# A change to a kernel

A Trainium2 kernel in Tile for eight cores. Each change is traced through the code before it is run; then its result is given, and at the end why.

## The inputs

From the reference program:

~~~python
kernel_name = 'mk_flamingo_gated_d1_seqx_r8_480754'
~~~

The reference program's inputs, by name, type and shape, before any split over the cores:

~~~text
x: bfloat16 [2, 256, 128]
ctx_1024: bfloat16 [2, 512, 128]
g_xattn: bfloat16 [1]
g_ffn: bfloat16 [1]
L0_xattn_Wq1: bfloat16 [128, 512]
L0_xattn_Wk1: bfloat16 [128, 512]
L0_xattn_Wv1: bfloat16 [128, 512]
L0_xattn_Wk2: bfloat16 [128, 512]
L0_xattn_Wv2: bfloat16 [128, 512]
L0_xattn_Wo: bfloat16 [512, 128]
L0_xattn_bo: bfloat16 [128]
L0_ffn_gate_w: bfloat16 [128, 8]
L0_ffn_gate_b: bfloat16 [8]
L0_ffn_w1: bfloat16 [8, 128, 512]
L0_ffn_b1: bfloat16 [8, 512]
L0_ffn_w2: bfloat16 [8, 512, 128]
L0_ffn_b2: bfloat16 [8, 128]
L0_ffn_ws1: bfloat16 [128, 512]
L0_ffn_bs1: bfloat16 [512]
L0_ffn_ws2: bfloat16 [512, 128]
L0_ffn_bs2: bfloat16 [128]
~~~

## The kernel

This version passes the check below. Lines that stand in the diff are not repeated here, as marked.

~~~python
import concourse.bass as bass
import concourse.tile as tile
from concourse import mybir
from concourse.libnrt import ArmIdentity
from concourse.kernels.custom_comms.operand import DstId, get_peer_info, remote_transfer
F32 = mybir.dt.float32
BF16 = mybir.dt.bfloat16
ALU = mybir.AluOpType
ACTF = mybir.ActivationFunctionType
AX = mybir.AxisListType
NARM = 256
PA_OF = {}
for _k in range(NARM):
    _a = ArmIdentity(_k, n=NARM)
    PA_OF[_k // 128, _a.logical] = _a.pa
def half_mask(mask, t):
    bits = [k for k in range(16) if mask >> k & 1]
    return sum(1 << k for k in bits[t::2])
def input_shard_spec():
    return {"x": ("core_a", None, None), "ctx_1024": ("core_a", None, None)}
def kernel(tc, ins, outs):
    nc = tc.nc
    out = outs[0]
    x, ctx = ins["x"], ins["ctx_1024"]
    W = lambda n: ins["L0_xattn_" + n]
    Fw = lambda n: ins["L0_ffn_" + n]
    with tc.sbuf_pool(name="sb", bufs=1) as sb, tc.psum_pool(name="ps", bufs=1) as ps, tc.manual_schedule():
        cnt = [0]
        def T(shape, dt, name):
            cnt[0] += 1
            return sb.tile(shape, dt, name=f"{name}_{cnt[0]}")
        def P(k, shape, dt=F32):
            cnt[0] += 1
            return ps.tile(shape, dt, name=f"p{cnt[0]}", tag=f"b{k}")
        xk = T([128, 2, 128], BF16, "xk")
        cx = T([128, 4, 128], BF16, "cx")
        wq = T([128, 512], BF16, "wq")
        wk1 = T([128, 512], BF16, "wk1")
        wk2 = T([128, 512], BF16, "wk2")
        wv1 = T([128, 512], BF16, "wv1")
        wv2 = T([128, 512], BF16, "wv2")
        wo = T([128, 4, 128], BF16, "wo")
        xr = T([64, 128], BF16, "xr")
        gg = T([128, 2], BF16, "gg")
        bo = T([64, 128], BF16, "bo")
        gw = T([128, 8], BF16, "gw")
        gb = T([128, 8], BF16, "gb")
        b1 = T([128, 512], BF16, "b1")
        b2 = T([128, 128], BF16, "b2")
        w1 = T([128, 9, 512], BF16, "w1")
        w2 = T([128, 9, 4, 128], BF16, "w2")
        nc.sync.dma_start(out=xk[:], in_=x[0, :, :].rearrange("(t p) d -> p t d", p=128))
        nc.scalar.dma_start(out=wk1[:], in_=W("Wk1")[:, :])
        nc.sync.dma_start(out=wk2[:], in_=W("Wk2")[:, :])
        nc.scalar.dma_start(out=cx[:], in_=ctx[0, :, :].rearrange("(p t) d -> p t d", t=4))
        nc.sync.dma_start(out=wq[:], in_=W("Wq1")[:, :])
        nc.sync.dma_start(out=wv1[:], in_=W("Wv1")[:, :])
        nc.sync.dma_start(out=wv2[:], in_=W("Wv2")[:, :])
        nc.sync.dma_start(out=w1[:, 0:8, :], in_=Fw("w1")[:, :, :].rearrange("e d h -> d e h"))
        nc.sync.dma_start(out=w1[:, 8, :], in_=Fw("ws1")[:, :])
        nc.sync.dma_start(out=w2[:, 8, :, :], in_=Fw("ws2")[:, :].rearrange("(p c) d -> p c d", c=4))
        nc.sync.dma_start(out=w2[:, 0:8, :, :], in_=Fw("w2")[:, :, :].rearrange("e (p c) d -> p e c d", c=4))
        zz = T([128, 128], BF16, "zz")
        nc.gpsimd.memset(zz[:], 0.0)
        ident = T([128, 128], BF16, "ident")
# ... lines 66 to 133 stand in the diff
                nc.tensor.matmul(pw[:, 0:cols], lhsT=zz[:], rhs=zz[:, 0:1].to_broadcast([128, cols]), start=True, stop=True)
        def tpe(k, src, n):
            p = P(k, [128, n, 128], BF16)
            for i in range(n):
                nc.tensor.transpose(p[:, i, :], src(i), ident[:])
            return p
# ... lines 140 to 212 stand in the diff
        safe = [False]
        units = [(0, (0, 1)), (0, (2, 3)), (0, (4, 5)), (1, (0, 1, 2)), (1, (3, 4, 5)), (2, (0, 1, 2)), (2, (3, 4, 5))]
        def gcols(g):
            i0, n = GR[g]
            return slice(i0 * 128, (i0 + n) * 128)
# ... lines 218 to 238 stand in the diff
                                     start=c == 0 and ii == 0, stop=c == 5 and ii == n - 1)
        def xmm(k):
            g, cs = units[k]
            if cs[0] == 0:
                pX[g] = P((3, 4, 3)[g], [128, 2, 128 * GR[g][1]])
            for c in cs:
                nc.tensor.matmul(pX[g][:, 0 if c < 2 else 1, :], lhsT=keysN[c], rhs=pe[g][:, c, :],
                                 start=c in (0, 2), stop=c in (1, 5))
        def xcopy(g, s, eng):
            (nc.scalar.copy if eng == "a" else nc.vector.tensor_copy)(out=X[g][:, s, :], in_=pX[g][:, s, :])
# ... lines 249 to 266 stand in the diff
                        nc.tensor.matmul(pO[g][:, ii, :], lhsT=wvz[:, s, hh, i0 + ii, :, :].rearrange("p h d -> p (h d)"),
                                         rhs=X[g][:, s, (2 * ii + hh) * 64:(2 * ii + hh + 1) * 64],
                                         start=s == 0 and ii == 0 and hh == 0, stop=s == 1 and ii == n - 1 and hh == 1)
        def onorm(g):
            i0, n = GR[g]
# ... lines 272 to 369 stand in the diff
            nc.vector.tensor_copy(out=lg[:], in_=pG[:])
            nb = T([128, 1], F32, "nb")
# ... lines 372 to 381 stand in the diff
            sel = T([128, 8], F32, "sel")
# ... lines 383 to 411 stand in the diff
        with tc.If(ok < 512):
            safe[0] = True
            for i in range(4):
                mx = T([128, 3], F32, "mx")
                for s, keys in enumerate((xnT, cxT)):
                    p = P(s, [128, 256 * (1 + s)])
                    nc.tensor.matmul(p[:], lhsT=Q[:, s, i * 128:(i + 1) * 128], rhs=keys[:].rearrange("p a b -> p (a b)"), start=True, stop=True)
                    nc.vector.reduce_max(out=mx[:, s:s + 1], in_=p[:], axis=AX.X)
                nc.vector.tensor_scalar(out=mx[:, 2:3], in0=mx[:, 0:1], scalar1=mx[:, 1:2], scalar2=-1.0, op0=ALU.max, op1=ALU.mult)
                nc.vector.tensor_scalar(out=dgm[:, i, :], in0=ident[:], scalar1=mx[:, 2:3], scalar2=None, op0=ALU.mult)
            run()
        with tc.collective(replica_groups=[list(range(8))], shared_outs=[every[:]], sems=1) as cc:
            (recv,) = cc.sems
            for arm in tc.SwitchCoreId([mybir.EngineType.Pool], n=NARM):
                r = arm.logical % 8
                base = arm.logical - r
                dst = PA_OF[arm.node_id_4, base]
                info = get_peer_info(arm.pa, dst)
                cc.remote_dma_fused([
                    remote_transfer(dst_ids=[DstId(rid=info.peer_routing_id, pnc=info.peer_pid)],
                                    dma_engine_mask=half_mask(info.peer_dma_mask, t), remote_sem=recv.sem,
                                    src=y[32 * t:32 * t + 32, :], dst=every[:, r, t, :])
                    for t in range(2)])
                if r == 0:
                    total = sum(bin(get_peer_info(PA_OF[arm.node_id_4, base + k], dst).peer_dma_mask).count("1") for k in range(8))
                    cc.wait_inc(recv, total, acquire=[every[:]])
        nc.sync.dma_start(out=out[:, :, :].rearrange("b s d -> (b s) d").rearrange("(r u t) f -> u r (t f)", r=8, t=2), in_=every[:].rearrange("u r t f -> u r (t f)"))
~~~

## The check

Each version is built for the chip and then run in the instruction-level simulator with its race detector on. The run must end, and the outputs must be finite and agree with the reference within bounds. A version can fail by a data race, a semaphore race, a deadlock, NaN or inf, wrong values, a read of memory that it has not written, or a refusal by the build. The simulator fills memory that was never written with NaN and refuses most reads of bytes that still belong to an earlier tile. Tile gives a tile its slot at its first write; tiles of one tag take their slots in the order in which the code first writes them, while other ready work may be reordered; a deadlock over slots is found when the kernel is built. The race detector takes semaphore waits and drains, with what follows from them, as order. Queue order serves between TensorE's matmuls and transposes, except in the row-tile case below; on another engine it does not order a compute instruction's write after an earlier compute instruction's read, whatever the distance. It also counts as data races, when nothing orders them, two engines on one PSUM bank and 32-partition quadrant, reads included; two matmuls from different row tiles of one tiling mode into one bank and quadrant; and two Pool instructions in which different Q7 cores both read or both write the same 16 partitions, the cores being counted from each operand's start partition. A wait on an engine's compute instruction covers its earlier compute instructions. Most reads of SBUF or PSUM bytes last written under another tensor's name are refused, padding included.

## Change 1, to the kernel above

~~~diff
--- before.py
+++ after.py
@@ -66,68 +66,18 @@
         nc.gpsimd.memset(ident[:], 0.0)
         nc.gpsimd.affine_select(out=ident[:], in_=ident[:], compare_op=ALU.not_equal, fill=1.0,
                                 base=0, pattern=[[-1, 128]], channel_multiplier=1)
-        nc.gpsimd.memset(b2[:], 0.0)
-        nc.gpsimd.memset(gb[:], 0.0)
+        junk = T([128, 1], F32, "junk")
+        nc.scalar.preload_act_table_set("natural_log_exp_and_others")
         jv = nc.vector.partition_id() % 4
+        qz = T([128, 4, 2, 64], BF16, "qz")
+        for hh in range(2):
+            nc.vector.memset(qz[64 * (1 - hh):64 * (2 - hh), :, hh, :], 0.0)
         eps = T([128, 1], F32, "eps")
         nc.vector.memset(eps[:], 1e-5)
-        nc.vector.memset(b1[:], 0.0)
-        wkz = [[T([128, 4, 128], BF16, f"wkz{s}{hh}") for hh in range(2)] for s in range(2)]
-        for s in range(2):
-            for hh in range(2):
-                (nc.vector if s == 0 else nc.gpsimd).memset(wkz[s][hh][64 * (1 - hh):64 * (2 - hh), :, :], 0.0)
         onec = T([128, 1], BF16, "onec")
         nc.vector.memset(onec[:], 1.0)
         nc.gpsimd.dma_start(out=gg[:, 0:1], in_=ins["g_xattn"][:].partition_broadcast(128))
         nc.gpsimd.dma_start(out=gg[:, 1:2], in_=ins["g_ffn"][:].partition_broadcast(128))
-        nc.gpsimd.dma_start(out=wo[:], in_=W("Wo")[:, :].rearrange("(i p) d -> p i d", p=128))
-        nc.gpsimd.dma_start(out=bo[:], in_=W("bo")[:].partition_broadcast(64))
-        wvz = T([128, 2, 2, 4, 2, 64], BF16, "wvz")
-        for hh in range(2):
-            for s in range(2):
-                nc.gpsimd.memset(wvz[:, s, hh, :, 1 - hh, :], 0.0)
-        for s, wv in enumerate((wv1, wv2)):
-            for hh in range(2):
-                nc.gpsimd.tensor_copy(out=wvz[:, s, hh, :, hh, :], in_=wv[:].rearrange("p (i h d) -> p i h d", i=4, h=2)[:, :, hh, :])
-        blk = T([128, 128], F32, "blk")
-        nc.gpsimd.memset(blk[:], 0.0)
-        nc.gpsimd.memset(blk[0:64, 0:64], 1.0)
-        nc.gpsimd.memset(blk[64:128, 64:128], 1.0)
-        id2 = T([128, 128], F32, "id2")
-        nc.gpsimd.memset(id2[:, 64:128], 0.0)
-        nc.gpsimd.tensor_tensor(out=id2[:, 0:64], in0=ident[:, 0:64], in1=ident[:, 64:128], op=ALU.add)
-        O = T([128, 4, 128], BF16, "O")
-        nc.gpsimd.memset(O[:, :, 64:128], 0.0)
-        nc.gpsimd.dma_start(out=b1[0:8, :], in_=Fw("b1")[:, :])
-        nc.gpsimd.dma_start(out=b1[8:9, :], in_=Fw("bs1")[:].unsqueeze(0))
-        jg = nc.gpsimd.partition_id() % 4
-        nc.gpsimd.dma_start(out=xr[:], in_=x[0, bass.ds(jg * 64, 64), :].rearrange("(u t) d -> t u d", t=2))
-        nc.gpsimd.dma_start(out=gw[:], in_=Fw("gate_w")[:, :])
-        nc.gpsimd.dma_start(out=gb[0:1, :], in_=Fw("gate_b")[:].unsqueeze(0))
-        nc.gpsimd.dma_start(out=b2[0:8, :], in_=Fw("b2")[:, :])
-        nc.gpsimd.dma_start(out=b2[8:9, :], in_=Fw("bs2")[:].unsqueeze(0))
-        IND = T([128, 10, 64], BF16, "IND")
-        nc.gpsimd.tensor_copy(out=IND[:, 0, :], in_=ident[:, 8:9].to_broadcast([128, 64]))
-        nc.gpsimd.tensor_copy(out=IND[:, 1:9, :], in_=ident[:, 0:8].unsqueeze(2).to_broadcast([128, 8, 64]))
-        nc.gpsimd.memset(IND[:, 9, :], 0.0)
-        xn2 = T([128, 128], BF16, "xn2")
-        nc.gpsimd.memset(xn2[:], 0.0)
-        onef = T([128, 128], F32, "onef")
-        nc.gpsimd.memset(onef[:], 1.0)
-        allo = T([128, 128], BF16, "allo")
-        nc.gpsimd.memset(allo[:], 1.0)
-        iot = T([128, 8], F32, "iot")
-        nc.gpsimd.iota(iot[:], pattern=[[1, 8]], base=0, channel_multiplier=0, allow_small_or_imprecise_dtypes=True)
-        mhalf = T([64, 1], F32, "mhalf")
-        nc.gpsimd.memset(mhalf[:], -0.5)
-        hs = [T([128, 2 if u < 4 else 1, 9, 64], BF16, f"h{u}") for u in range(5)]
-        for u in range(5):
-            for k in range(2 if u < 4 else 1):
-                nc.gpsimd.memset(hs[u][:, k, 0:9:2, :], 0.0)
-        every = T([32, 8, 2, 128], BF16, "every")
-        nc.gpsimd.memset(every[:], 0.0)
-        junk = T([128, 1], F32, "junk")
-        nc.scalar.activation(out=junk[:], in_=eps[:], func=ACTF.Sqrt)
         pw = P(4, [128, 512])
         def warm(n, cols=512):
             for _ in range(n):
@@ -140,73 +90,122 @@
         warm(6)
         st = T([128, 2, 6], F32, "st")
         mv = T([128, 2, 2], F32, "mv")
+        rs = T([128, 2], F32, "rs")
+        lv = T([128, 2], F32, "lv")
+        xn = T([128, 2, 128], BF16, "xn")
         for t in range(2):
             nc.vector.bn_stats(out=st[:, t, :], in_=xk[:, t, :])
-        for t in range(2):
             nc.vector.bn_aggr(out=mv[:, t, :], in_=st[:, t, :])
-        sd = T([128, 2], F32, "sd")
-        nc.scalar.activation(out=sd[:], in_=mv[:, :, 1], func=ACTF.Sqrt, bias=eps[:])
-        rs = T([128, 2], F32, "rs")
-        nc.vector.reciprocal(out=rs[:], in_=sd[:])
-        xn = T([128, 2, 128], BF16, "xn")
+            nc.scalar.activation(out=lv[:, t:t + 1], in_=mv[:, t, 1:2], func=ACTF.Ln, bias=eps[:])
+            nc.scalar.activation(out=rs[:, t:t + 1], in_=lv[:, t:t + 1], func=ACTF.Exp, scale=-0.5)
         for t in range(2):
             nc.vector.tensor_scalar(out=xn[:, t, :], in0=xk[:, t, :], scalar1=mv[:, t, 0:1], scalar2=rs[:, t:t + 1],
                                     op0=ALU.subtract, op1=ALU.mult)
+        nc.gpsimd.dma_start(out=wo[:], in_=W("Wo")[:, :].rearrange("(i p) d -> p i d", p=128))
+        nc.gpsimd.dma_start(out=bo[:], in_=W("bo")[:].partition_broadcast(64))
+        wvz = T([128, 2, 2, 4, 2, 64], BF16, "wvz")
+        for hh in range(2):
+            for s in range(2):
+                nc.gpsimd.memset(wvz[:, s, hh, :, 1 - hh, :], 0.0)
+        for s, wv in enumerate((wv1, wv2)):
+            for hh in range(2):
+                nc.gpsimd.tensor_copy(out=wvz[:, s, hh, :, hh, :], in_=wv[:].rearrange("p (i h d) -> p i h d", i=4, h=2)[:, :, hh, :])
+        blk = T([128, 128], BF16, "blk")
+        nc.gpsimd.memset(blk[:], 0.0)
+        nc.gpsimd.memset(blk[0:64, 0:64], 1.0)
+        nc.gpsimd.memset(blk[64:128, 64:128], 1.0)
+        id2 = T([128, 64], F32, "id2")
+        nc.gpsimd.tensor_tensor(out=id2[:], in0=ident[:, 0:64], in1=ident[:, 64:128], op=ALU.add)
+        O = T([128, 4, 128], BF16, "O")
+        nc.gpsimd.memset(O[:, :, 64:128], 0.0)
+        nc.gpsimd.memset(b1[:], 0.0)
+        nc.gpsimd.memset(gb[:], 0.0)
+        nc.gpsimd.memset(b2[:], 0.0)
+        nc.gpsimd.dma_start(out=b1[0:8, :], in_=Fw("b1")[:, :])
+        nc.gpsimd.dma_start(out=b1[8:9, :], in_=Fw("bs1")[:].unsqueeze(0))
+        jg = nc.gpsimd.partition_id() % 4
+        nc.gpsimd.dma_start(out=xr[:], in_=x[0, bass.ds(jg * 64, 64), :].rearrange("(u t) d -> t u d", t=2))
+        nc.gpsimd.dma_start(out=gw[:], in_=Fw("gate_w")[:, :])
+        nc.gpsimd.dma_start(out=gb[0:1, :], in_=Fw("gate_b")[:].unsqueeze(0))
+        nc.gpsimd.dma_start(out=b2[0:8, :], in_=Fw("b2")[:, :])
+        nc.gpsimd.dma_start(out=b2[8:9, :], in_=Fw("bs2")[:].unsqueeze(0))
+        IND = T([128, 9, 64], BF16, "IND")
+        nc.gpsimd.tensor_copy(out=IND[:, 0, :], in_=ident[:, 8:9].to_broadcast([128, 64]))
+        nc.gpsimd.tensor_copy(out=IND[:, 1:9, :], in_=ident[:, 0:8].unsqueeze(2).to_broadcast([128, 8, 64]))
+        xn2 = T([128, 128], BF16, "xn2")
+        nc.gpsimd.memset(xn2[:], 0.0)
+        zT = T([128, 128], BF16, "zT")
+        nc.gpsimd.memset(zT[:, 64:128], 0.0)
+        comb = T([128, 128], BF16, "comb")
+        nc.gpsimd.memset(comb[:], 0.0)
+        combT = T([128, 128], BF16, "combT")
+        nc.gpsimd.memset(combT[:, 64:128], 0.0)
+        onef = T([128, 128], F32, "onef")
+        nc.gpsimd.memset(onef[:], 1.0)
+        allo = T([128, 128], BF16, "allo")
+        nc.gpsimd.memset(allo[:], 1.0)
+        iot = T([128, 8], F32, "iot")
+        nc.gpsimd.iota(iot[:], pattern=[[1, 8]], base=0, channel_multiplier=0, allow_small_or_imprecise_dtypes=True)
+        M = [T([128, 3, 64], BF16, f"M{u}") for u in range(5)]
+        for u in range(5):
+            nc.gpsimd.memset(M[u][:, (1 if u == 0 else 2):3, :], 0.0)
+        every = T([32, 8, 2, 128], BF16, "every")
+        nc.gpsimd.memset(every[:], 0.0)
         cxT = T([128, 4, 128], BF16, "cxT")
         xnT = T([128, 2, 128], BF16, "xnT")
         xqT = T([128, 2, 32], BF16, "xqT")
-        qT = T([128, 4, 64], BF16, "qT")
+        wkT = [T([128, 4, 128], BF16, f"wkT{s}") for s in range(2)]
         p1 = tpe(0, lambda i: wk1[:, i * 128:(i + 1) * 128], 4)
         p2 = tpe(1, lambda i: wk2[:, i * 128:(i + 1) * 128], 4)
         p4 = tpe(3, lambda i: xn[:, i, :], 2)
+        nc.scalar.copy(out=wkT[0][:], in_=p1[:])
+        nc.scalar.copy(out=wkT[1][:], in_=p2[:])
+        nc.vector.tensor_copy(out=xqT[:], in_=p4[:].rearrange("p a b -> p (a b)")[:, bass.ds(jv * 64, 64)].rearrange("p (u t) -> p t u", t=2))
+        p3 = tpe(2, lambda i: cx[:, i, :], 4)
+        Q = T([128, 2, 512], BF16, "Q")
+        pQ = [P(6 + s, [128, 4, 2, 64]) for s in range(2)]
         half = lambda hh: slice(64 * hh, 64 * hh + 64)
-        nc.vector.tensor_copy(out=wkz[0][0][half(0), :, :], in_=p1[half(0), :, :])
-        nc.vector.tensor_copy(out=xqT[:], in_=p4[:].rearrange("p a b -> p (a b)")[:, bass.ds(jv * 64, 64)].rearrange("p (u t) -> p t u", t=2))
-        nc.vector.tensor_copy(out=wkz[0][1][half(1), :, :], in_=p1[half(1), :, :])
+        pq = []
+        for b in range(2):
+            p = P((5, 0)[b], [128, 2, 64])
+            for ii in range(2):
+                i = 2 * b + ii
+                nc.tensor.matmul(p[:, ii, :], lhsT=wq[:, i * 128:(i + 1) * 128], rhs=xqT[:].rearrange("p t u -> p (t u)"),
+                                 start=True, stop=True)
+            pq.append(p)
         for hh in range(2):
-            nc.scalar.copy(out=wkz[1][hh][half(hh), :, :], in_=p2[half(hh), :, :])
-        p3 = tpe(2, lambda i: cx[:, i, :], 4)
-        warm(1, 128)
-        pq = P(5, [128, 4, 64])
-        for i in range(4):
-            nc.tensor.matmul(pq[:, i, :], lhsT=wq[:, i * 128:(i + 1) * 128], rhs=xqT[:].rearrange("p t u -> p (t u)"),
-                             start=True, stop=True)
-        warm(4, 128)
-        nc.vector.tensor_scalar(out=qT[:], in0=pq[:], scalar1=0.125, scalar2=None, op0=ALU.mult)
+            nc.vector.tensor_scalar(out=qz[half(hh), 0:2, hh, :], in0=pq[0][half(hh), :, :], scalar1=0.125, scalar2=None, op0=ALU.mult)
+            nc.scalar.activation(out=qz[half(hh), 2:4, hh, :], in_=pq[1][half(hh), :, :], func=ACTF.Copy, scale=0.125)
+        warm(3, 128)
         nc.vector.tensor_copy(out=xnT[:], in_=p4[:])
         nc.scalar.copy(out=cxT[:], in_=p3[:])
-        Q = T([128, 2, 512], BF16, "Q")
-        pQ = []
-        for s in range(2):
-            p = P(6 + s, [128, 4, 2, 64])
-            for hh in range(2):
-                for i in range(4):
-                    nc.tensor.matmul(p[:, i, hh, :], lhsT=wkz[s][hh][:, i, :], rhs=qT[:, i, :], start=True, stop=True)
-            pQ.append(p[:].rearrange("p i h n -> p (i h n)"))
-        warm(2, 128)
-        nc.scalar.activation(out=junk[:], in_=eps[:], func=ACTF.Exp)
-        for cols in (slice(0, 256), slice(256, 512)):
+        for b in range(2):
             for s in range(2):
-                nc.vector.tensor_copy(out=Q[:, s, cols], in_=pQ[s][:, cols])
+                for i in (2 * b, 2 * b + 1):
+                    nc.tensor.matmul(pQ[s][:, i, :, :], lhsT=wkT[s][:, i, :], rhs=qz[:, i, :, :], start=True, stop=True)
+        for b in range(2):
+            for s in range(2):
+                (nc.vector.tensor_copy if s == 0 else nc.scalar.copy)(
+                    out=Q[:, s, 256 * b:256 * b + 256], in_=pQ[s][:, 2 * b:2 * b + 2, :, :].rearrange("p i h n -> p (i h n)"))
         eg = T([128, 2], F32, "eg")
         tgf = T([128, 2], F32, "tgf")
         tg, tf = tgf[:, 0:1], tgf[:, 1:2]
         tfh = T([128, 1], F32, "tfh")
-        cbp = T([128, 3], F32, "cbp")
         xrb = T([64, 128], F32, "xrb")
         def gates():
             nc.vector.tensor_scalar(out=eg[:], in0=eg[:], scalar1=1.0, scalar2=None, op0=ALU.add)
             nc.vector.reciprocal(out=eg[:], in_=eg[:])
             nc.vector.tensor_scalar(out=tgf[:], in0=eg[:], scalar1=2.0, scalar2=-1.0, op0=ALU.mult, op1=ALU.add)
-            nc.vector.tensor_copy(out=cbp[0:64, 0:1], in_=tf[0:64, :])
+            nc.vector.tensor_copy(out=comb[:, 8:9], in_=tf)
             nc.vector.tensor_scalar(out=tfh[:], in0=tf, scalar1=0.5, scalar2=None, op0=ALU.mult)
+            nc.vector.scalar_tensor_tensor(out=xrb[:], in0=bo[:], scalar=tg[0:64, :], in1=xr[:], op0=ALU.mult, op1=ALU.add)
         keysT = [xnT[:, 0, :], xnT[:, 1, :]] + [cxT[:, t, :] for t in range(4)]
         keysN = [xn[:, 0, :], xn[:, 1, :]] + [cx[:, t, :] for t in range(4)]
         GR = ((0, 2), (2, 1), (3, 1))
         pe = [T([128, 6, 128 * n], BF16, f"pe{g}") for g, (_, n) in enumerate(GR)]
         X = [T([128, 2, 128 * n], BF16, f"X{g}") for g, (_, n) in enumerate(GR)]
         rc = T([128, 4], F32, "rc")
-        dg = T([128, 4, 64], F32, "dg")
+        dg = T([128, 4, 64], BF16, "dg")
         rl = T([128, 4, 64], F32, "rl")
         pX, pO, pL, pB, pSs, pR = {}, {}, {}, {}, {}, {}
         dgm = T([128, 4, 128], BF16, "dgm")
@@ -218,21 +217,19 @@
         def smm(k):
             g, cs = units[k]
             n = 128 * GR[g][1]
-            pS = P(k % 3, [128, len(cs), n])
+            pS = P((0, 1, 2, 4, 0, 1, 2)[k], [128, len(cs), n])
             for z, c in enumerate(cs):
                 nc.tensor.matmul(pS[:, z, :], lhsT=keysT[c], rhs=Q[:, 0 if c < 2 else 1, gcols(g)], start=z == 0, stop=False if safe[0] else z == len(cs) - 1)
                 if safe[0]:
                     i0, m = GR[g]
                     nc.tensor.matmul(pS[:, z, :], lhsT=allo[:], rhs=dgm[:, i0:i0 + m, :], start=False, stop=z == len(cs) - 1)
             pSs[k] = pS
-        def expo(k):
-            g, cs = units[k]
             nc.scalar.activation(out=pe[g][:, cs[0]:cs[-1] + 1, :], in_=pSs[k][:], func=ACTF.Exp)
         def lmm(k):
             g, cs = units[k]
             n = GR[g][1]
             if cs[0] == 0:
-                pL[g] = P(5, [128, n])
+                pL[g] = P((5, 6, 7)[g], [128, n])
             for c in cs:
                 for ii in range(n):
                     nc.tensor.matmul(pL[g][:, ii:ii + 1], lhsT=pe[g][:, c, ii * 128:(ii + 1) * 128], rhs=onec[:],
@@ -249,18 +246,18 @@
         def recip(g):
             i0, n = GR[g]
             nc.vector.reciprocal(out=rc[:, i0:i0 + n], in_=pL[g][:])
-            nc.vector.tensor_tensor(out=dg[:, i0:i0 + n, :], in0=id2[:, 0:64].unsqueeze(1).to_broadcast([128, n, 64]),
+            nc.vector.tensor_tensor(out=dg[:, i0:i0 + n, :], in0=id2[:].unsqueeze(1).to_broadcast([128, n, 64]),
                                     in1=rc[:, i0:i0 + n].unsqueeze(2).to_broadcast([128, n, 64]), op=ALU.mult)
         def bmm(g):
             i0, n = GR[g]
-            pB[g] = P((1, 2, 0)[g], [128, n, 64])
+            pB[g] = P((0, 2, 6)[g], [128, n, 64])
             nc.tensor.matmul(pB[g][:], lhsT=blk[:], rhs=dg[:, i0:i0 + n, :], start=True, stop=True)
         def rlcopy(g, eng):
             i0, n = GR[g]
             (nc.scalar.copy if eng == "a" else nc.vector.tensor_copy)(out=rl[:, i0:i0 + n, :], in_=pB[g][:])
         def omm(g):
             i0, n = GR[g]
-            pO[g] = P((6, 1, 6)[g], [128, n, 64])
+            pO[g] = P((1, 0, 1)[g], [128, n, 64])
             for s in range(2):
                 for ii in range(n):
                     for hh in range(2):
@@ -272,98 +269,98 @@
             nc.vector.tensor_tensor(out=O[:, i0:i0 + n, 0:64], in0=pO[g][:], in1=rl[:, i0:i0 + n, :], op=ALU.mult)
         def rmm(g):
             i0, n = GR[g]
+            if g == 0:
+                pR[0] = P(5, [128, 128])
             for i in range(i0, i0 + n):
                 nc.tensor.matmul(pR[0][:], lhsT=O[:, i, :], rhs=wo[:, i, :], start=i == 0, stop=i == 3)
         y = T([64, 128], BF16, "y")
         flag = T([1, 1], mybir.dt.int32, "flag")
+        pwd = {}
         def warm(n, cols=512):
             for _ in range(n):
                 nc.tensor.matmul(pwd[0][:, 0:cols], lhsT=zz[:], rhs=zz[:, 0:1].to_broadcast([128, cols]), start=True, stop=True)
-        pwd = {}
         def run():
-            pR[0] = P(7, [128, 128])
-            smm(0); smm(1); smm(2)
+            if safe[0]:
+                nc.scalar.preload_act_table_set("natural_log_exp_and_others")
             if not safe[0]:
                 nc.scalar.activation(out=eg[:], in_=gg[:], func=ACTF.Exp, scale=-2.0)
-            expo(0); expo(1); expo(2)
-            smm(3); expo(3); xmm(0); lmm(0); xcopy(0, 0, "v")
-            smm(4); expo(4); xmm(1); lmm(1)
+            smm(0); smm(1); smm(2); smm(3)
             if not safe[0]:
                 gates()
-            smm(5); expo(5); lmm(2); xmm(2); recip(0); xcopy(0, 1, "v")
-            smm(6); expo(6); bmm(0); rlcopy(0, "v"); xmm(3); lmm(3); lmm(4); xmm(4); xcopy(1, 0, "v"); recip(1); omm(0)
-            xcopy(1, 1, "a"); onorm(0)
-            lmm(5); lmm(6); xmm(5); xmm(6); bmm(1); recip(2)
-            rlcopy(1, "a"); xcopy(2, 0, "a"); xcopy(2, 1, "a")
-            omm(1); onorm(1)
+            lmm(0); xmm(0); xcopy(0, 0, "v")
+            smm(4); lmm(1); xmm(1)
+            smm(5); lmm(2); recip(0); xmm(2); xcopy(0, 1, "v")
+            smm(6); lmm(3); xmm(3); xcopy(1, 0, "v")
+            bmm(0); rlcopy(0, "v")
+            lmm(4); recip(1); xmm(4); xcopy(1, 1, "v")
+            omm(0); onorm(0)
+            lmm(5); xmm(5); xcopy(2, 0, "v")
+            bmm(1); rlcopy(1, "a"); omm(1); onorm(1)
+            lmm(6); recip(2); xmm(6); xcopy(2, 1, "a")
+            rmm(0)
             bmm(2); rlcopy(2, "a"); omm(2); onorm(2)
-            nc.scalar.activation(out=junk[:], in_=eps[:], func=ACTF.Sqrt)
-            rmm(0); rmm(1)
-            pwd[0] = P(4, [128, 512])
-            warm(1, 256); rmm(2)
-            nc.vector.scalar_tensor_tensor(out=xrb[:], in0=bo[:], scalar=tg[0:64, :], in1=xr[:], op0=ALU.mult, op1=ALU.add)
+            rmm(1); rmm(2)
             x2 = T([64, 128], F32, "x2")
             nc.vector.scalar_tensor_tensor(out=x2[:], in0=pR[0][0:64, :], scalar=tg[0:64, :], in1=xrb[:], op0=ALU.mult, op1=ALU.add)
-            order = [8, 0, 1, 2, 3, 4, 5, 6, 7]
+            order = [(8,), (0, 1), (2, 3), (4, 5), (6, 7)]
             b1v = b1[:].rearrange("k (p c) -> k c p", c=4)
             pH = []
-            for u in range(5):
-                m = 2 if u < 4 else 1
+            for u, es in enumerate(order):
+                m = len(es)
+                j = 0 if u == 0 else es[0] + 1
                 p = P(u, [128, m, 4, 64])
                 for c in range(4):
-                    nc.tensor.matmul(p[:, :, c, :], lhsT=b1v[:, c, :], rhs=IND[:, 2 * u:2 * u + m, :],
-                                     start=c == 0, stop=False)
+                    nc.tensor.matmul(p[:, :, c, :], lhsT=b1v[:, c, :], rhs=IND[:, j:j + m, :], start=c == 0, stop=False)
                 pH.append(p)
             st2 = T([64, 6], F32, "st2")
             mv2 = T([64, 2], F32, "mv2")
+            rs2 = T([64, 1], F32, "rs2")
             nc.vector.bn_stats(out=st2[:], in_=x2[:])
             nc.vector.bn_aggr(out=mv2[:], in_=st2[:])
-            sd2 = T([64, 1], F32, "sd2")
-            nc.scalar.activation(out=sd2[:], in_=mv2[:, 1:2], func=ACTF.Sqrt, bias=eps[0:64, :])
+            lv2 = T([64, 1], F32, "lv2")
+            nc.scalar.activation(out=lv2[:], in_=mv2[:, 1:2], func=ACTF.Ln, bias=eps[0:64, :])
+            nc.scalar.activation(out=rs2[:], in_=lv2[:], func=ACTF.Exp, scale=-0.5)
             nc.scalar.activation(out=junk[:], in_=eps[:], func=ACTF.Gelu)
+            cl = T([128, 4], F32, "cl")
             if not safe[0]:
-                cl = T([128, 4], F32, "cl")
                 nc.vector.tensor_scalar(out=cl[:], in0=rc[:], scalar1=1e-15, scalar2=1e15, op0=ALU.max, op1=ALU.min)
                 nc.vector.tensor_tensor(out=cl[:], in0=cl[:], in1=rc[:], op=ALU.is_equal)
-            rs2 = T([64, 1], F32, "rs2")
-            nc.vector.reciprocal(out=rs2[:], in_=sd2[:])
             nc.vector.tensor_scalar(out=xn2[0:64, :], in0=x2[:], scalar1=mv2[:, 0:1], scalar2=rs2[:], op0=ALU.subtract, op1=ALU.mult)
             pwd[0] = P(6, [128, 512])
-            warm(5, 256)
+            warm(3, 256)
             if not safe[0]:
-                pF = P(7, [128, 4])
+                pF = P(6, [128, 4])
                 nc.tensor.matmul(pF[:], lhsT=onef[:], rhs=cl[:], start=True, stop=True)
-            pT = P(5, [128, 128])
-            nc.tensor.matmul(pT[:], lhsT=xn2[:], rhs=ident[:, 0:64].unsqueeze(1).to_broadcast([128, 2, 64]), start=True, stop=True)
-            zT = T([128, 128], BF16, "zT")
-            nc.vector.tensor_copy(out=zT[:], in_=pT[:])
+            pT = P(7, [128, 64])
+            nc.tensor.matmul(pT[:], lhsT=xn2[:], rhs=ident[:, 0:64], start=True, stop=True)
+            nc.vector.tensor_copy(out=zT[:, 0:64], in_=pT[:])
             if not safe[0]:
                 with nc.allow_low_precision(reason="integer counts up to 512 are exact"):
                     nc.vector.tensor_reduce(out=flag[:], in_=pF[0:1, :], axis=AX.X, op=ALU.add)
-            warm(2, 256)
-            pG = P(6, [128, 8])
             def f1(u):
-                m = 2 if u < 4 else 1
-                for k in range(m):
-                    w1v = w1[:, order[2 * u + k], :].rearrange("d (p c) -> d c p", c=4)
+                for k, e in enumerate(order[u]):
+                    w1v = w1[:, e, :].rearrange("d (p c) -> d c p", c=4)
                     for c in range(4):
                         nc.tensor.matmul(pH[u][:, k, c, :], lhsT=w1v[:, c, :], rhs=zT[:, 0:64], start=False,
-                                         stop=c == 3 and k == m - 1)
-            def gelu(u):
-                nc.scalar.activation(out=hs[u][:, :, 1:9:2, :], in_=pH[u][:], func=ACTF.Gelu)
-            def f2(u, ks, bank):
-                p = P(bank, [128, 128])
-                n = 2 * u + ks[0]
-                nc.tensor.matmul(p[:], lhsT=IND[:, n:n + 2, :].rearrange("p a b -> p (a b)"), rhs=b2[:], start=True, stop=False)
-                for z, k in enumerate(ks):
+                                         stop=c == 3 and k == len(order[u]) - 1)
+            hs = [T([128, len(es), 4, 64], BF16, f"h{u}") for u, es in enumerate(order)]
+            def gelu(u, ks=slice(0, 2)):
+                ks = slice(ks.start, min(ks.stop, len(order[u])))
+                nc.scalar.activation(out=hs[u][:, ks, :, :], in_=pH[u][:, ks, :, :], func=ACTF.Gelu)
+            pY = {}
+            def f2(u, ks=(0, 1)):
+                es = order[u]
+                if ks[0] == 0:
+                    pY[u] = P((0, 1, 2, 3, 5)[u], [128, len(es), 64])
+                for k in ks[:len(es)]:
                     for c in range(4):
-                        b0 = 2 * c + 1 - z
-                        nc.tensor.matmul(p[:], lhsT=hs[u][:, k, b0:b0 + 2, :].rearrange("p a b -> p (a b)"),
-                                         rhs=w2[:, order[2 * u + k], c, :], start=False, stop=c == 3 and z == len(ks) - 1)
-                return p
+                        nc.tensor.matmul(pY[u][:, k, :], lhsT=w2[:, es[k], c, :], rhs=hs[u][:, k, c, :],
+                                         start=k == 0 and c == 0, stop=c == 3 and k == len(es) - 1)
+            pG = P(6, [128, 8])
             nc.tensor.matmul(pG[:], lhsT=ident[:, 0:1].to_broadcast([128, 128]), rhs=gb[:], start=True, stop=False)
             nc.tensor.matmul(pG[:], lhsT=zT[:], rhs=gw[:], start=False, stop=True)
             f1(0); gelu(0)
+            f1(1)
             m8 = T([128, 8], F32, "m8")
             nc.vector.max(out=m8[:], in_=pG[:])
             lg = T([128, 8], F32, "lg")
@@ -372,10 +369,9 @@
             nc.vector.tensor_scalar(out=nb[:], in0=m8[:, 0:1], scalar1=m8[:, 1:2], scalar2=-0.5, op0=ALU.add, op1=ALU.mult)
             i8 = T([128, 8], mybir.dt.uint32, "i8")
             nc.vector.max_index(out=i8[:], in_max=m8[:], in_values=lg[:])
-            f1(1); f1(2)
             th = T([128, 8], F32, "th")
             nc.scalar.activation(out=th[:], in_=lg[:], func=ACTF.Tanh, bias=nb[:])
-            gelu(1); gelu(2)
+            gelu(1)
             mk = T([128, 2, 8], F32, "mk")
             nc.vector.tensor_tensor(out=mk[:], in0=iot[:].unsqueeze(1).to_broadcast([128, 2, 8]),
                                     in1=i8[:, 0:2].unsqueeze(2).to_broadcast([128, 2, 8]), op=ALU.is_equal)
@@ -383,29 +379,44 @@
             nc.vector.tensor_tensor(out=sel[:], in0=mk[:, 0, :], in1=mk[:, 1, :], op=ALU.add)
             sg = T([128, 8], F32, "sg")
             nc.vector.tensor_scalar(out=sg[:], in0=th[:], scalar1=1.0, scalar2=tfh[:], op0=ALU.add, op1=ALU.mult)
-            nc.vector.tensor_tensor(out=cbp[64:128, 0:3], in0=sg[64:128, 0:6:2], in1=sel[64:128, 0:6:2], op=ALU.mult)
-            nc.vector.tensor_tensor(out=cbp[0:64, 1:3], in0=sg[0:64, 1:5:2], in1=sel[0:64, 1:5:2], op=ALU.mult)
-            cbs = T([64, 3], F32, "cbs")
-            nc.vector.tensor_tensor(out=cbs[:], in0=sg[0:64, 5:8], in1=sel[0:64, 5:8], op=ALU.mult)
-            pY0 = f2(0, (0, 1), 7)
-            acc = [T([128, 128], F32, f"acc{u}") for u in range(3)]
-            nc.vector.tensor_scalar(out=acc[0][:], in0=pY0[:], scalar1=cbp[:, 0:1], scalar2=None, op0=ALU.mult)
-            f1(3); gelu(3)
-            pY1 = f2(1, (0, 1), 5)
-            nc.vector.scalar_tensor_tensor(out=acc[1][:], in0=pY1[:], scalar=cbp[:, 1:2], in1=acc[0][:], op0=ALU.mult, op1=ALU.add)
-            f1(4); gelu(4)
-            pY2 = f2(2, (0, 1), 0)
-            nc.vector.scalar_tensor_tensor(out=acc[2][:], in0=pY2[:], scalar=cbp[:, 2:3], in1=acc[1][:], op0=ALU.mult, op1=ALU.add)
-            p5 = f2(3, (0,), 7)
-            p6 = f2(3, (1,), 5)
-            p7 = f2(4, (0,), 2)
-            pS = P(1, [128, 128])
-            nc.tensor.matmul(pS[:], lhsT=id2[:], rhs=acc[2][:], start=True, stop=True)
-            z = [T([64, 128], F32, f"z{k}") for k in range(3)]
-            nc.vector.scalar_tensor_tensor(out=z[0][:], in0=p5[0:64, :], scalar=cbs[:, 0:1], in1=x2[:], op0=ALU.mult, op1=ALU.add)
-            nc.vector.scalar_tensor_tensor(out=z[1][:], in0=p6[0:64, :], scalar=cbs[:, 1:2], in1=z[0][:], op0=ALU.mult, op1=ALU.add)
-            nc.vector.tensor_tensor(out=z[2][:], in0=pS[0:64, :], in1=z[1][:], op=ALU.add)
-            nc.vector.scalar_tensor_tensor(out=y[:], in0=p7[0:64, :], scalar=cbs[:, 2:3], in1=z[2][:], op0=ALU.mult, op1=ALU.add)
+            nc.vector.tensor_tensor(out=comb[:, 0:8], in0=sg[:], in1=sel[:], op=ALU.mult)
+            f1(2); gelu(2)
+            f1(3); f1(4)
+            Cb = T([128, 8, 64], F32, "Cb")
+            pC = []
+            for b in range(2):
+                p = P((5, 7)[b], [128, 4, 64])
+                for k in range(4):
+                    nc.tensor.matmul(p[:, k, :], lhsT=comb[:, 4 * b + k:4 * b + k + 1].to_broadcast([128, 128]), rhs=ident[:, 0:64],
+                                     start=k == 0, stop=k == 3)
+                pC.append(p)
+            pCT = P(6, [128, 64])
+            nc.tensor.matmul(pCT[:], lhsT=comb[:], rhs=ident[:, 0:64], start=True, stop=True)
+            f2(0)
+            for b in range(2):
+                nc.vector.tensor_copy(out=Cb[:, 4 * b:4 * b + 4, :], in_=pC[b][:])
+            nc.vector.tensor_copy(out=combT[:, 0:64], in_=pCT[:])
+            nc.vector.tensor_scalar(out=M[0][:, 0, :], in0=pY[0][:, 0, :], scalar1=tf, scalar2=None, op0=ALU.mult)
+            gelu(3); gelu(4, slice(0, 1)); gelu(4, slice(1, 2))
+            pZ = P(7, [128, 128])
+            def mm(u, ks=slice(0, 2)):
+                e = order[u][ks.start]
+                n = ks.stop - ks.start
+                nc.vector.tensor_tensor(out=M[u][:, ks, :], in0=pY[u][:, ks, :], in1=Cb[:, e:e + n, :], op=ALU.mult)
+            def zmm(u, k):
+                nc.tensor.matmul(pZ[:], lhsT=M[u][:, k:k + 2, :].rearrange("p a b -> p (a b)"), rhs=ident[:], start=False,
+                                 stop=u == 4 and k == 1)
+            f2(1); mm(1)
+            nc.tensor.matmul(pZ[:], lhsT=combT[:], rhs=b2[:], start=True, stop=False)
+            zmm(0, 0)
+            f2(2); mm(2)
+            zmm(1, 0); zmm(1, 1)
+            f2(3); mm(3)
+            zmm(2, 0); zmm(2, 1)
+            f2(4, (0,)); f2(4, (1,)); mm(4)
+            zmm(3, 0); zmm(3, 1)
+            zmm(4, 0); zmm(4, 1)
+            nc.vector.tensor_tensor(out=y[:], in0=pZ[0:64, :], in1=x2[:], op=ALU.add)
         run()
         ok = nc.values_load(flag[0:1, 0:1], engines=[mybir.EngineType.PE, mybir.EngineType.Activation, mybir.EngineType.DVE],
                             min_val=0, max_val=1024)
~~~

### Trace

1. Hunks in order.
   - Setup: the b2, gb and b1 memsets move. `wkz` goes. `junk`, `qz` and an activation-table preload arrive.
   - Layer norm: Sqrt plus reciprocal becomes Ln then Exp(-0.5·).
   - Pool constants move later: `blk` becomes BF16, `id2` becomes [128,64], `IND` has 9 slots, and `zT`, `comb`, `combT`, `M` are new.
   - Q path: `wkT`, zero-padded `qz`, `pq` in banks 5 and 0, `pQ` in 6 and 7.
   - `gates()` writes `comb[:, 8:9]` and `xrb`; `dg` becomes BF16.
   - Attention: the exponential joins `smm`; banks change for smm, pL, pB, pO and pR; `run()` is reordered.
   - FFN: token-column outputs `pY`, weights `Cb`, products `M`, sum `pZ`.

2. Q path. `qz` is zeroed on partitions `64 * (1 - hh):64 * (2 - hh)` of column hh: partitions 64-127 for hh=0, 0-63 for hh=1. The scaled writes fill `half(hh)` of the same column: i=0,1 by VectorE, i=2,3 by ScalarE. All four quarters are written. `wkT[s]` is the transpose of wk, [head dim, i, d], so `pQ[s][:, i, :, :]` equals wk times q for head hh only, as the removed `wkz` gave. Columns run (i h n), and `256 * b` selects i = 2b, 2b+1. Values agree.

3. Does `pq[1]` in bank 0 block? Bank 0 held `p1`, whose only reader is `nc.scalar.copy(out=wkT[0][:], in_=p1[:])`, which needs nothing from `pq`. No cycle. Each pQ matmul has `start=True` on its own 128 columns. The Trainium skill's PSUM page says such a start clears bits over the bank and leaves data; nothing accumulates there. The copies of half b=0 follow all matmuls in code, and dependencies are kept by bank, so TensorE does not write beside the read.

4. Normalisation. lv = ln(var + 1e-5), rs = exp(-0.5·lv), which is 1/sqrt(var + eps). `eps` is memset on VectorE before. The named set holds both exp and ln according to the ScalarE page. All columns of `rs` and `lv` used are written.

5. Attention banks, first run:
   - bank 0: pq1, smm0, smm4, pB0, pO1
   - bank 1: p2, smm1, smm5, pO0, pO2
   - bank 2: p3, smm2, smm6, pB1
   - bank 3: p4, pX0, pX2
   - bank 4: pw, smm3, pX1
   - bank 5: pq0, pL0, pR
   - bank 6: pQ0, pL1, pB2
   - bank 7: pQ1, pL2

   Does a first write come ahead of an earlier tile's last access? smm4 waits for the exponential of smm0, issued long before. pX1 in bank 4 waits for the exponential of smm3. pO1 waits for `rlcopy(0, "v")`, which follows bmm(0). pR waits for recip(0). pB2 waits for recip(1). pX2 waits for `xcopy(0, 1, "v")`. Each releasing instruction precedes on its own queue and needs only earlier matmuls. No deadlock.

6. Accumulation. In xmm(0) c=0 starts slot 0 and c=1 finishes it. In xmm(1) c=2 starts slot 1, clearing the bank's bits, yet slot 0 has no further adds. For g=1, xmm(3) does c=0,1,2 and xmm(4) adds c=3,4,5 onto set bits. rmm(0) starts at i=0; rmm(1) and rmm(2) add in bank 5, which no other tile enters meanwhile.

7. Does BF16 `dg` lose too much? `blk` times a diagonal picks one term, so the cost is one bf16 rounding of 1/L. `pe`, `X` and `O` are already BF16. `gates()` takes `bo` and `xr` from Pool-queue DMAs that depend on no VectorE result of `run()`. In the safe rerun `xrb`, `comb[:, 8:9]` and `tfh` persist.

8. FFN entry. pH takes banks 0-4 after pO1, pO2, pB1, pX2 and pX1, all read earlier in code. The last m=2 unit is 2·4·64·4 = 2048 bytes, one bank. IND indices: u=0 j=0 (row 8), u=1 j=1:3, u=4 j=7:9, inside 9 slots. Bank 6 goes pB2, pwd, pF, pG, pCT; bank 7 goes pL2, pT, pC1, pZ. pF's reader is the flag reduction, issued before pG's first matmul. pCT waits for the readers of pG, which produced `comb`. No cycle.

9. Unwritten bytes? `zT[:, 64:128]` and `combT[:, 64:128]` are Pool zeros and the copies fill 0:64. Rows 64-127 of pG hold gate_b, so `comb` there is finite, and `ident[:, 0:64]` multiplies it by zero. `M[0]` slots 1:3 and `M[1..4]` slot 2 are zeros, and the products fill the rest. In the safe rerun `cl` is created and neither written nor read.

10. Combination. `pY[u][:, k, :]` is [d, token]. `Cb[:, e, n]` = comb[n, e]. With e=0, n=2 for u=1 and e=6 for u=4, `Cb[:, 6:8, :]` fits. zmm(1,0) takes M slots 0:2: pZ rows 0-63 get expert 0, rows 64-127 expert 1, unused. zmm(1,1) takes slots 1:3: rows 0-63 get expert 1. zmm(0,0) gives the shared expert scaled by `tf`. The first pZ matmul has `start=True` and adds bias rows 0-8 through `combT`; row 8 carries tf for bs2. The last, u=4 and k=1, stops. Only rows 0-63 are read.

11. FFN slots: pY0 to pY3 reuse banks 0-3 after the matching gelu. ScalarE runs gelu(0), tanh, gelu(1), gelu(2), gelu(3) and the two gelu(4), with inputs all from earlier matmuls. pY4 in bank 5 waits for the `Cb` copy of pC0. f2(4,(0,)) starts and f2(4,(1,)) overwrites cleared columns. This closes too.

12. Operand legality: 2-byte SBUF matmul pairs throughout, except F32 `onef` with F32 `cl`. Pool touches no PSUM. VectorE takes one PSUM input each time. The added If content is on TensorE, ScalarE and VectorE, engines that load `ok`.

13. Weighing: no fault was found. The riskiest new access is the pZ read through shifted slots of `M`, closed by `nc.gpsimd.memset(M[u][:, (1 if u == 0 else 2):3, :], 0.0)`. Residual doubt lies in rounding of `comb` and `M`, and in the preload call. The forecast is a pass.

Verdict before the run: it passes the check (chance of passing: 84 in 100).

### Result

The version passed the check.

## Why change 1 passed

A near version was refused by the build:

~~~text
AssertionError: tensor_scalar on nc.gpsimd: op0=add and op1=pow must each be one of bypass, add, subtract, mult, max, min, is_equal, is_gt, is_ge, is_le, is_lt, the Pool engine's TENSOR_SCALAR op set (neuron-cc: NCC_IXCG966 "Instruction engine check failed (Pool)"; a bit-vector op pair is a Vector-engine-only form there, NCC_IBIR766). not_equal and the bit-vector ops run on nc.vector.tensor_scalar; divide, pow, mod and abs_max on neither engine's tensor_scalar
~~~

From that version to this one (the hunks that bear on the fault; 3 others are left out):

~~~diff
--- before.py
+++ after.py
@@ -68,9 +68,11 @@
                                 base=0, pattern=[[-1, 128]], channel_multiplier=1)
         junk = T([128, 1], F32, "junk")
-        nc.scalar.activation(out=junk[:], in_=zz[:, 0:1], func=ACTF.Exp)
+        nc.scalar.preload_act_table_set("natural_log_exp_and_others")
         jv = nc.vector.partition_id() % 4
         qz = T([128, 4, 2, 64], BF16, "qz")
         for hh in range(2):
             nc.vector.memset(qz[64 * (1 - hh):64 * (2 - hh), :, hh, :], 0.0)
+        eps = T([128, 1], F32, "eps")
+        nc.vector.memset(eps[:], 1e-5)
         onec = T([128, 1], BF16, "onec")
         nc.vector.memset(onec[:], 1.0)
@@ -90,9 +92,11 @@
         mv = T([128, 2, 2], F32, "mv")
         rs = T([128, 2], F32, "rs")
+        lv = T([128, 2], F32, "lv")
         xn = T([128, 2, 128], BF16, "xn")
         for t in range(2):
             nc.vector.bn_stats(out=st[:, t, :], in_=xk[:, t, :])
             nc.vector.bn_aggr(out=mv[:, t, :], in_=st[:, t, :])
-            nc.gpsimd.tensor_scalar(out=rs[:, t:t + 1], in0=mv[:, t, 1:2], scalar1=1e-5, scalar2=-0.5, op0=ALU.add, op1=ALU.pow)
+            nc.scalar.activation(out=lv[:, t:t + 1], in_=mv[:, t, 1:2], func=ACTF.Ln, bias=eps[:])
+            nc.scalar.activation(out=rs[:, t:t + 1], in_=lv[:, t:t + 1], func=ACTF.Exp, scale=-0.5)
         for t in range(2):
             nc.vector.tensor_scalar(out=xn[:, t, :], in0=xk[:, t, :], scalar1=mv[:, t, 0:1], scalar2=rs[:, t:t + 1],
@@ -313,11 +318,24 @@
             nc.vector.bn_stats(out=st2[:], in_=x2[:])
             nc.vector.bn_aggr(out=mv2[:], in_=st2[:])
-            nc.gpsimd.tensor_scalar(out=rs2[:], in0=mv2[:, 1:2], scalar1=1e-5, scalar2=-0.5, op0=ALU.add, op1=ALU.pow)
+            lv2 = T([64, 1], F32, "lv2")
+            nc.scalar.activation(out=lv2[:], in_=mv2[:, 1:2], func=ACTF.Ln, bias=eps[0:64, :])
+            nc.scalar.activation(out=rs2[:], in_=lv2[:], func=ACTF.Exp, scale=-0.5)
+            nc.scalar.activation(out=junk[:], in_=eps[:], func=ACTF.Gelu)
+            cl = T([128, 4], F32, "cl")
+            if not safe[0]:
+                nc.vector.tensor_scalar(out=cl[:], in0=rc[:], scalar1=1e-15, scalar2=1e15, op0=ALU.max, op1=ALU.min)
+                nc.vector.tensor_tensor(out=cl[:], in0=cl[:], in1=rc[:], op=ALU.is_equal)
             nc.vector.tensor_scalar(out=xn2[0:64, :], in0=x2[:], scalar1=mv2[:, 0:1], scalar2=rs2[:], op0=ALU.subtract, op1=ALU.mult)
             pwd[0] = P(6, [128, 512])
             warm(3, 256)
+            if not safe[0]:
+                pF = P(6, [128, 4])
+                nc.tensor.matmul(pF[:], lhsT=onef[:], rhs=cl[:], start=True, stop=True)
             pT = P(7, [128, 64])
             nc.tensor.matmul(pT[:], lhsT=xn2[:], rhs=ident[:, 0:64], start=True, stop=True)
             nc.vector.tensor_copy(out=zT[:, 0:64], in_=pT[:])
+            if not safe[0]:
+                with nc.allow_low_precision(reason="integer counts up to 512 are exact"):
+                    nc.vector.tensor_reduce(out=flag[:], in_=pF[0:1, :], axis=AX.X, op=ALU.add)
             def f1(u):
                 for k, e in enumerate(order[u]):
~~~

The place most easily broken is the inverse square root in the two layer norms. This version takes it on ScalarE: `func=ACTF.Ln, bias=eps[:]`, then `func=ACTF.Exp, scale=-0.5`, which is (var + 1e-5)^-0.5, with `eps` filled by `nc.vector.memset(eps[:], 1e-5)`.

The near version wrote `nc.gpsimd.tensor_scalar(out=rs[:, t:t + 1], in0=mv[:, t, 1:2], scalar1=1e-5, scalar2=-0.5, op0=ALU.add, op1=ALU.pow)`, and the same form for `rs2`. The message rejects exactly the pair op0=add and op1=pow on Pool. The deciding rule is the message's: both ops of a Pool tensor_scalar must come from its listed set, and pow is on neither engine's.

The replacement uses only activations. The ScalarE page lists exp and ln together in `natural_log_exp_and_others`, the set that is preloaded.

The tensor_scalar calls that remain are on VectorE, with ops such as subtract, mult, add, max and min. The printed hunks also swap an Exp activation on `junk` for the table preload, add a Gelu one and add the flag test after it; the message names none of these. Chip behaviour: not run.

The trace in hindsight. The forecast was right. Step 4 decided it on the formula and the table set; step 12 took up operand legality but never examined the tensor_scalar op pairs, the rule the near version broke.

False, step 1: `junk` does not arrive and `zT` is not new. The kernel before the change has both, and the change moves them. Step 5's list for bank 0 also leaves out `p1`, which step 3 treats.

False, step 11: not all the ScalarE inputs come from matmuls. The tanh reads `lg` and `nb`, which VectorE writes earlier in code, so the order still closes.

False, step 8: the readers of pG "produced `comb`". `nc.vector.max` and the copy into `lg` read pG; `comb[:, 0:8]` is made later from `sg` and `sel`. The absence of a cycle stands.

The pass settles step 13's doubts about rounding and the preload call for this check.

To carry over. When an inverse square root moves between engines, check each op of the instruction against that engine's allowed set as well as the formula; here the message allows pow on neither engine's tensor_scalar.
